# A change to a kernel

A Trainium2 kernel in raw Bass. Each change is traced through the code before it is run; then its result is given, and at the end why.

## The inputs

From the reference program:

~~~python
kernel_name = 'mk_early_fusion_d1_tok_img1024_r4_b2ac00'
~~~

The reference program's inputs, by name, type and shape:

~~~text
x: float32 [8, 256, 64, 2]
txt: float32 [8, 128, 256]
L0_tok_log_dt: float32 [256]
L0_tok_inv_A_real: float32 [256, 64]
L0_tok_A_imag: float32 [256, 64]
L0_tok_B_ri: float32 [256, 64, 2]
L0_attn_W_k: float32 [256, 256]
L0_attn_W_v: float32 [256, 256]
L0_attn_W_q: float32 [256, 256]
L0_ffn_router_w: float32 [8, 256]
L0_ffn_experts_bias: float32 [8]
L0_ffn_w1: float32 [8, 256, 512]
L0_ffn_w3: float32 [8, 256, 512]
L0_ffn_w2: float32 [8, 512, 256]
L0_ffn_sw1: float32 [1, 256, 512]
L0_ffn_sw3: float32 [1, 256, 512]
L0_ffn_sw2: float32 [1, 512, 256]
~~~

## The kernel

This version passes the check below. Parts that the changes do not touch are left out, as marked.

~~~python
from contextlib import ExitStack
import concourse.bass as bass
from concourse import mybir
from concourse.alu_op_type import AluOpType as ALU
F32 = mybir.dt.float32
F32R = mybir.dt.float32r
I32 = mybir.dt.int32
ACT = mybir.ActivationFunctionType
AX_X = mybir.AxisListType.X
P = 128
LN_EPS = 1e-5
NORM_EPS = 1e-6
def early_fusion_kernel(nc, x, txt, log_dt, inv_A_real, A_imag, B_ri, W_k, W_v, W_q,
                        router_w, experts_bias, w1, w3, w2, sw1, sw3, sw2, out):
    T, H, N, _ = x.shape
    TXT = txt.shape[1]
    D = txt.shape[2]
    HH = H // P
    BT = (H + TXT) // P
    G = T * BT
    BLK = 8
    NB = D // BLK
    E, HID = router_w.shape[0], w1.shape[2]
    KF = D // P
    KH = HID // P
    BQ = 32
    AP_ = D // BQ
    CA = T * AP_
    NS = 2 * G + E - 1
    LATE = G - 2 * BT
    CG = G // 2
    CH = 16
    NCH = P // CH
    NG = NCH // 2
    CW = P // NG
    with ExitStack() as ctx:
        def sb(name, shape, dt=F32, c=ctx):
            return c.enter_context(nc.sbuf_tensor(name, shape, dt))
        def ps(name, shape, c=ctx):
            return c.enter_context(nc.psum_tensor(name, shape, F32))
        def sem(name):
            return ctx.enter_context(nc.semaphore(name))
        rows_mem = ExitStack()
        wT = sb("wT", [P, KF, 3 * D], c=rows_mem)
        X = sb("X", [P, G, D], c=rows_mem)
        sg = sb("sg", [P, HID], c=rows_mem)
        rows_mem.close()
        W1h = sb("W1h", [P, E * KF * HID], F32R)
# ... lines 49 to 85 left out
        Q = sb("Q", [P, 2, P, BQ + 1], c=ssm)
# ... lines 87 to 90 left out
        Z = sb("Z", [P, BQ, P], c=ssm)
        ssm.close()
        scan = ExitStack()
        KVQ = sb("KVQ", [P, G, 3, D], c=scan)
        S = sb("S", [P, BT, NB, BLK, BLK], c=scan)
# ... lines 96 to 100 left out
        NN = BT * NB
# ... lines 102 to 114 left out
        EW = 2 * KF * HID
        we_mem = ExitStack()
        WE = sb("WE", [P, E * EW], c=we_mem)
        we_mem.close()
        WEl = sb("WEl", [P, E * EW], F32R)
        EV = KH * D
        raw_mem = ExitStack()
        W2 = sb("W2", [P, E * EV], c=raw_mem)
        raw_mem.close()
        W2l = sb("W2l", [P, E * EV], F32R)
        wslot = sb("wslot", [P, NS])
        gidx = sb("gidx", [P, NS])
# ... lines 127 to 132 left out
        M = sb("M", [P, 2, G, E], c=route_mem)
# ... lines 134 to 153 left out
        xTe = sb("xTe", [P, 2, KF, P])
        sge = sb("sge", [P, 2, HID])
        ae = aa[:, 0:2].rearrange("p r k n -> p r (k n)")
        aTe = sb("aTe", [P, 2, 2, KH, P], F32R)
        ysc = sb("ysc", [P, 2, D])
        W2h = sb("W2h", [P, E * EV], F32R)
        xn2_rows = nc.dram_tensor("xn2_rows", (G * P, D), F32).ap()
        row_sums = nc.dram_tensor("row_sums", (G * P + P, D), F32).ap()
# ... lines 162 to 174 left out
        pq = ps("pq", [P, 512])
        pg = ps("pg", [P, HID])
        pu = ps("pu", [P, HID])
        pa = ps("pa", [P, KH, P])
        py = ps("py", [P, 512])
        names = []
        names += """ld_a ld_c0 ld_c1 ld_b ld_w ld_r ld_txt ld_sh ld_dt ld_bias""".split()
        names += """id0 ident_ready ta_done tc_done tw_done tr_done exp_done b2_done wt_copied
                    rwt_copied dve_ssm pool_ssm dc_ready q_pool_in q_dve qi_ready w_in wr_ready wi_ready
                    ssm_sum z_copied zt_done xa_copied xd_copied st1_done var1 sd1 rstd1_done""".split()
        names += """xn1_ready t1_done xt1_ready proj_done kvq_ready ksq_ready n2_ready root_ready
                    eps_added rn_ready kn_ready xs_copied nv_one var2_ready mean2_ready a1_done a2_done
                    a3_done outer_ready u_ready tanh_done o_ready half_ready sq_ready sl_ready h1_ready
                    x2_ready st2_done mv2_ready xn2_ready t2_done xt2_ready logit_done gs_done gu_done
                    sg_ready m_done y_done y_added logit_ready""".split()
        names += """stored xn2_st0 xn2_st1 xn2_st2 ld_we ld_w2 tables_ready route masks_ready counts_done
                    exp2_done slots_ready onehot_ready place_ready onehot_used tabs_ready sums_set
                    gather_turn scatter_turn gcol_ready scol_ready gathered0 gathered1 ysc_ready
                    scattered te_done xte_ready g_done sge_ready u_done ae_ready ate_done ate_ready atl_ready w1_high w1_low xtl_ready w2_high w2_low
                    ye_done""".split()
        s = {n: sem(n) for n in names}
        block = ctx.enter_context(nc.Block())
        def w1_parts(c):
            return (slice(2 * c * KF * HID, 2 * (c + 1) * KF * HID),
                    lambda W: W[:, 2 * c * EW:2 * (c + 1) * EW].rearrange("p (e n) -> p e n", e=2)[:, :, 0:KF * HID])
        xv = X[:, :, :].rearrange("p (c q) (a b) -> p c q a b", q=BT, b=BQ)
        AHEAD, LAST_LAG = 2 * BT, 7
        def run_experts(eng, step):
            for n in range(4):
                step(n, n % 2)
            with eng.Fori(2, NS // 2 - 1) as h:
                for r in range(2):
                    step(2 * h + r, r, h)
            for n in range(NS // 2 * 2 - 2, NS + 1):
                step(n, n % 2)
        def run(eng, step):
            lo, hi = 3 * BT, G - 2 * BT
            for g in range(lo):
                step(g, lambda lag, g=g: 0 <= g - lag < G)
            with eng.Fori(lo // BT, hi // BT) as t:
                for bt in range(BT):
                    step(t * BT + bt, lambda lag: True, bt, t)
            for g in range(hi, G + LAST_LAG):
                step(g, lambda lag, g=g: 0 <= g - lag < G)
        def late(i):
            return isinstance(i, int) and i >= LATE
        @block.sync
        def _(sp):
# ... lines 223 to 235 left out
            def load_expert(e):
                for k, w in enumerate((w1, w3)):
                    sp.dma_start(WE[:, e * EW + k * KF * HID:e * EW + (k + 1) * KF * HID].rearrange(
                        "p (k n) -> p k n", n=HID), w[e].rearrange("(k p) n -> p k n", p=P)
                        ).then_inc(s["ld_we"], 16)
            left = [min(-(-(e + 1) * EW // (3 * D)), G) for e in range(E)]
            def step(g, has, bt=None, t=None):
                b = g % BT if bt is None else bt
                if has(5):
                    i = g - 5
                    sp.wait_ge(s["xn2_ready"], i + 1)
                    rows = xn2_rows.rearrange("(g p) d -> p g d", p=P)[:, ix(i), :]
                    sp.dma_start(rows, xn2[:, (b - 5) % BT][:, None, :]).then_inc(s[f"xn2_st{(b - 5) % BT}"], 16)
                if t is None and g >= G - 2 * BT:
                    for e in range(E):
                        if left[e] < G - 1 and max(left[e], G - 2 * BT) == g:
                            sp.wait_ge(s["o_ready"], left[e])
                            load_expert(e)
            run(sp, step)
            sp.wait_ge(s["o_ready"], G)
            for e in range(E):
                if left[e] >= G - 1:
                    load_expert(e)
            for e in range(E):
                sp.dma_start(W2[:, e * EV:(e + 1) * EV].rearrange("p (k n) -> p k n", n=D),
                             w2[e].rearrange("(k p) n -> p k n", p=P)).then_inc(s["ld_w2"], 16)
            for lo, hi in ((0, LATE), (LATE, G - 1), (G - 1, G)):
                sp.wait_ge(s["y_added"], hi)
                sp.dma_start(row_sums[lo * P:hi * P].rearrange("(g p) d -> p g d", p=P), X[:, lo:hi]
                             ).then_inc(s["sums_set"], 16)
            sp.wait_ge(s["scattered"], 16 * NS)
            sp.dma_start(out.rearrange("t r d -> (t r) d"), row_sums[0:G * P]).then_inc(s["stored"], 16)
            sp.wait_ge(s["stored"], 16)
        @block.gpsimd
        def _(pool):
            pool.memset(ident[:], 0.0).then_inc(s["id0"], 1)
            pool.wait_ge(s["id0"], 1)
            pool.affine_select(out=ident[:], in_=ident[:], compare_op=ALU.not_equal, fill=1.0, base=0,
                               pattern=[[-1, P]], channel_multiplier=1).then_inc(s["ident_ready"], 1)
            pool.memset(ones[:], 1.0).then_inc(s["tables_ready"], 1)
            pool.wait_ge(s["tables_ready"], 1)
            pool.affine_select(out=tri[:], in_=ones[:], compare_op=ALU.is_gt, fill=0.0, base=0,
                               pattern=[[1, P]], channel_multiplier=-1).then_inc(s["tables_ready"], 1)
            for table, pattern, base, per_row in ((iota, [[1, P]], 0, 0), (row1, [[P, G]], 1, 1),
                                                  (pad1, [[0, 1]], G * P + 1, 1), (steps, [[P, G]], 0, 0),
# ... lines 281 to 285 left out
            for gr in range(NG):
                cs = slice(gr * CW, (gr + 1) * CW)
                for k, (A, (m, w)) in enumerate(levels):
                    level = gr * len(levels) + k
                    pool.wait_ge(s["q_pool_in"], level + 1)
                    if k == 0 and gr > 0:
# ... lines 292 to 301 left out
                pool.wait_ge(s["dc_ready"], 2 * gr + 2)
                pool.wait_ge(s["q_pool_in"], (gr + 1) * len(levels) + 1)
                pool.wait_ge(s["qi_ready"], (gr + 1) * len(levels))
                for j in (2 * gr, 2 * gr + 1):
                    sl_ = slice(j * CH, (j + 1) * CH)
                    d = Dc[:, 1, sl_, :, None].to_broadcast([P, CH, T, AP_])
                    pp = Pw[:, 0, sl_, None, :].to_broadcast([P, CH, T, AP_])
# ... lines 309 to 341 left out
            def kn(i, b, ti):
                if b == 0:
                    pool.wait_ge(s["rn_ready"], ti + 1)
                k = KVQ[:, ix(i), 0].rearrange("p a (n j) -> p (a n) j", j=BLK)
                pool.tensor_tensor(k, k, rn[:, b * NB:(b + 1) * NB, None].to_broadcast([P, NB, BLK]), ALU.mult
                                   ).then_inc(s["kn_ready"], 1)
# ... lines 348 to 350 left out
            for j in range(0, 2 * G, CG):
                k, g, c = j // G, j % G, j // CG
                pool.wait_ge(s["onehot_ready"], c + 1)
                if c >= 2:
                    pool.wait_ge(s["onehot_used"], c - 1)
                for w, by in enumerate((row1[:, g:g + CG, None], wt[:, k, g:g + CG, None])):
                    pool.tensor_tensor(B1[:, c % 2, :, w], eq[:, c % 2], by.to_broadcast([P, CG, NS]), ALU.mult
                                       ).then_inc(s["place_ready"], 1)
            def gather(n, r):
                pool.wait_ge(s["gcol_ready"], n + 1)
                if gt(n, 1):
                    pool.wait_ge(s["te_done"], n - 1)
                pool.sem_inc(s["gather_turn"], 1)
                pool.indirect_dma_start(out=xg[:, r], out_offset=None, in_=xn2_rows,
                                        in_offset=bass.IndirectOffsetOnAxis(ap=gcol[r][:], axis=0)
                                        ).then_inc(s[f"gathered{r}"], 16)
            for i in range(BT):
                pool.wait_ge(s[f"xn2_st{i}"], 16 * (G // BT))
            gather(0, 0)
            gather(1, 1)
            def expert(n, r, h=None):
                if not isinstance(n, int) or n + 2 < NS:
                    gather(n + 2, r)
                if 1 <= n <= NS if isinstance(n, int) else True:
                    pool.wait_ge(s["ysc_ready"], n)
                    pool.wait_ge(s["scol_ready"], n)
                    if gt(n, 1):
                        pool.wait_ge(s["scattered"], 16 * (n - 1))
                    else:
                        pool.wait_ge(s["sums_set"], 48)
                    pool.sem_inc(s["scatter_turn"], 1)
                    pool.indirect_dma_start(
                        out=row_sums, out_offset=bass.IndirectOffsetOnAxis(ap=scol[1 - r][:], axis=0),
                        in_=ysc[:, 1 - r], in_offset=None, compute_op=ALU.add).then_inc(s["scattered"], 16)
            run_experts(pool, expert)
        @block.scalar
        def _(act):
            act.dma_start(inB[:], B_ri.rearrange("(q p) n r -> p q n r", p=P)).then_inc(s["ld_b"], 16)
            for i, w in enumerate((W_k, W_v, W_q)):
                act.dma_start(wraw[:, i], w.rearrange("(k p) f -> p k f", p=P)).then_inc(s["ld_w"], 16)
            act.dma_start(rraw[:], router_w).then_inc(s["ld_r"], 16)
            act.dma_start(biasb[:], experts_bias.rearrange("(a e) -> a e", a=1).to_broadcast([P, E])
                          ).then_inc(s["ld_bias"], 16)
            act.wait_ge(s["ld_dt"], 16 * HH)
            act.activation(dt[:], dt[:], ACT.Exp).then_inc(s["exp_done"], 1)
# ... lines 396 to 401 left out
            act.activation(wT[:].rearrange("p k (w o) -> p k w o", w=3), pW[:, :, :].rearrange(
                "p w (k o) -> p k w o", k=KF), ACT.Copy).then_inc(s["wt_copied"], 1)
            act.wait_ge(s["tr_done"], 1)
            act.activation(rwT[:], pA[:, 0, 0:KF * E].rearrange("p (k e) -> p k e", k=KF), ACT.Copy
                           ).then_inc(s["rwt_copied"], 1)
            for j in range(NCH):
                act.wait_ge(s["ssm_sum"], j + 1)
                act.activation(Z[:, :, j * CH:(j + 1) * CH].rearrange("p b h -> p h b"), pZ[:, j % 2], ACT.Copy
                               ).then_inc(s["z_copied"], 1)
            for j in range(BQ // 4):
                act.wait_ge(s["zt_done"], j + 1)
                act.activation(x_slot(xv, 0, j), pX[:, j % 2, :, 0], ACT.Copy).then_inc(s["xa_copied"], 1)
            act.wait_ge(s["var1"], 1)
            act.activation(rstd1[:, 0:AHEAD], rstd1[:, 0:AHEAD], ACT.Sqrt).then_inc(s["sd1"], 1)
            def front(i):
                act.wait_ge(s["t1_done"], i + 1)
                if gt(i, 0):
                    act.wait_ge(s["proj_done"], i)
                act.activation(xT1[:], tp[:, 0].rearrange("p (k n) -> p k n", k=KF), ACT.Copy
                               ).then_inc(s["xt1_ready"], 1)
            def front2(i, kv=pkv, qq=pq):
                act.wait_ge(s["proj_done"], i + 1)
                kvq = KVQ[:, ix(i)].rearrange("p a w d -> p (a w) d")
                act.activation(kvq[:, 0:2], kv[:].rearrange("p (w d) -> p w d", w=2), ACT.Copy
                               ).then_inc(s["kvq_ready"], 1)
                act.activation(kvq[:, 2], qq[:, 0:D], ACT.Copy).then_inc(s["kvq_ready"], 1)
                if gt(i, 0):
                    act.wait_ge(s["n2_ready"], i)
                act.activation(ksq[:].rearrange("p n j -> p (n j)"), kv[:, 0:D], ACT.Square
                               ).then_inc(s["ksq_ready"], 1)
            def root(n):
                act.wait_ge(s["n2_ready"], min(n * BT + BT, G) if isinstance(n, int) else n * BT + BT)
                if gt(n, 0):
                    act.wait_ge(s["rn_ready"], n)
                act.activation(sd[:], nv[:], ACT.Sqrt).then_inc(s["root_ready"], 1)
# ... lines 437 to 446 left out
            def state(g, b):
                act.wait_ge(s["u_ready"], g + 1)
                act.activation(S[:, b], S[:, b], ACT.Tanh).then_inc(s["tanh_done"], 1)
            def step(g, has, bt=None, t=None):
# ... lines 451 to 459 left out
                if has(6):
                    i = g - 6
                    act.wait_ge(s["t2_done"], i + 1)
                    if gt(i, 0) and not late(i):
                        act.wait_ge(s["gu_done"], i)
                    act.activation(xT2 if not late(i) else xTl[:, i - LATE], tp[:, 1].rearrange("p (k n) -> p k n", k=KF), ACT.Copy
                                   ).then_inc(s["xt2_ready"], 1)
                if has(3):
                    act.wait_ge(s["x2_ready"], g - 2)
                    act.activation(X[:, ix(g - 3)].rearrange("p a d -> p (a d)"), xs[:, (b - 3) % BT], ACT.Copy
                                   ).then_inc(s["xs_copied"], 1)
                if has(-AHEAD):
                    front2(g + AHEAD)
                if has(0) and gt(g, BT - 1):
                    state(g, b)
                if has(1):
                    c = (b - 1) % BT
                    act.wait_ge(s["sq_ready"], g)
                    if gt(g, BT):
                        act.wait_ge(s["x2_ready"], g - BT)
                    act.activation(sl[:, c], Sq[:, c], ACT.Silu).then_inc(s["sl_ready"], 1)
                if has(6) and not late(g - 6):
                    i = g - 6
                    act.wait_ge(s["gs_done"], i + 1)
                    if gt(i, 0):
                        act.wait_ge(s["m_done"], i)
                    act.activation(sg[:], pg[:], ACT.Silu).then_inc(s["sg_ready"], 1)
            run(act, step)
            def w1_high(c):
                o, i = w1_parts(c)
                act.activation(W1h[:, o].rearrange("p (e n) -> p e n", e=2), i(WE), ACT.Copy
                               ).then_inc(s["w1_high"], 1)
            for i in range(LATE, G + 1):
                if LATE + 2 < i < G:
                    act.wait_ge(s["ld_we"], 16 * 2 * E)
                    act.wait_ge(s["proj_done"], G)
                    act.wait_ge(s["sums_set"], 16)
                    w1_high(i - LATE - 3)
                if i < G:
                    act.wait_ge(s["gs_done"], i + 1)
                    act.wait_ge(s["m_done"], i)
                    act.activation(sg[:], pg[:], ACT.Silu).then_inc(s["sg_ready"], 1)
                if i == LATE + 1:
                    act.wait_ge(s["masks_ready"], 2)
                    act.activation(wt[:, 1], den2[:], ACT.Exp).then_inc(s["exp2_done"], 1)
            act.wait_ge(s["ld_w2"], 16 * E)
            act.wait_ge(s["onehot_used"], 2 * G // CG)
            for c in range(E // 2):
                q = slice(2 * c * EV, 2 * (c + 1) * EV)
                act.activation(W2h[:, q], W2[:, q], ACT.Copy).then_inc(s["w2_high"], 1)
            act.wait_ge(s["y_added"], G)
            act.wait_ge(s["sums_set"], 48)
            w1_high(E // 2 - 1)
            def turned(n, r):
                turned_rows = (pkv, pq)[r][:, 0:D].rearrange("p (k n) -> p k n", k=KF)
                act.wait_ge(s["te_done"], n + 1)
                if gt(n, 1):
                    act.wait_ge(s["u_done"], n - 1)
                    act.wait_ge(s["xtl_ready"], n - 1)
                act.activation(xTr[:, r, 0], turned_rows, ACT.Copy).then_inc(s["xte_ready"], 1)
                act.activation(xTe[:, r], turned_rows, ACT.Copy).then_inc(s["xte_ready"], 1)
            turned(0, 0)
            def expert(n, r, h=None):
                if not isinstance(n, int) or n < NS:
                    act.wait_ge(s["g_done"], n + 1)
                    if gt(n, 1):
                        act.wait_ge(s["ae_ready"], n - 1)
                    act.activation(sge[:, r], pg[:], ACT.Silu).then_inc(s["sge_ready"], 1)
                if 1 <= n <= NS if isinstance(n, int) else True:
                    act.wait_ge(s["ate_done"], n)
                    if gt(n, 2):
                        act.wait_ge(s["ye_done"], n - 2)
                    act.activation(aTe[:, 1 - r, 0], pa[:], ACT.Copy).then_inc(s["ate_ready"], 1)
                if not isinstance(n, int) or n + 1 < NS:
                    turned(n + 1, 1 - r)
            run_experts(act, expert)
        @block.vector
        def _(dve):
            chain = [0]
            def link(ins):
                chain[0] += 1
                ins.then_inc(s["dve_ssm"], 1)
                dve.wait_ge(s["dve_ssm"], chain[0])
# ... lines 543 to 565 left out
            for gr in range(NG):
                cs = slice(gr * CW, (gr + 1) * CW)
                for k, (A, (m, w)) in enumerate(levels):
                    level = gr * len(levels) + k
                    if k == 0 and gr > 0:
                        dve.wait_ge(s["wi_ready"], 2 * gr)
# ... lines 572 to 584 left out
                    link(dve.tensor_tensor(A[:, 0, cs, m + 1:m + 1 + w], qt[:, 0, 0:CW, 0:w], qt[:, 1, 0:CW, 0:w],
                                           ALU.subtract))
                    if k + 1 == len(levels) or levels[k + 1][0] is A:
                        dve.wait_ge(s["qi_ready"], level + 1)
                        dve.engine_nop().then_inc(s["q_pool_in"], 1)
                if gr == 0:
                    dve.wait_ge(s["tc_done"], 1)
                for o, (re, im) in enumerate(((0, 1), (1, 2))):
                    d2 = [B2[:, i, cs, None].to_broadcast([P, CW, T]) for i in (re, im)]
                    link(dve.tensor_tensor(Dc[:, o, cs], cr[:, 0, cs], d2[0], ALU.mult))
# ... lines 595 to 597 left out
                for j in (2 * gr, 2 * gr + 1):
                    sl_ = slice(j * CH, (j + 1) * CH)
                    d = [Dc[:, r, sl_, :, None].to_broadcast([P, CH, T, AP_]) for r in range(2)]
                    pp = [Pw[:, r, sl_, None, :].to_broadcast([P, CH, T, AP_]) for r in range(2)]
# ... lines 602 to 618 left out
            def statistics(tiles):
                for g in tiles:
                    if g % BT < BT - 1:
                        dve.bn_stats(st1[:, g], X[:, g]).then_inc(s["st1_done"], 1)
                        counted[0] += 1
                dve.wait_ge(s["st1_done"], counted[0])
                for g in tiles:
                    dve.bn_aggr(mv1[:, g], st1[:, g]).then_inc(s["st1_done"], 1)
                    counted[0] += 1
                dve.wait_ge(s["st1_done"], counted[0])
                dve.tensor_scalar(rstd1[:, tiles[0]:tiles[-1] + 1], mv1[:, tiles[0]:tiles[-1] + 1, 1], LN_EPS, None,
                                  ALU.add).then_inc(s["var1"], 1)
# ... lines 631 to 634 left out
            def rows(i, b):
                if gt(i, BT - 1):
                    dve.wait_ge(s["t1_done"], i - BT + 1)
                dve.tensor_scalar(xn1[:, b], X[:, ix(i)].rearrange("p a d -> p (a d)"),
                                  mv1[:, ix(i), 0:1].rearrange("p a b -> p (a b)"), rstd1[:, ix(i)],
                                  ALU.subtract, ALU.mult).then_inc(s["xn1_ready"], 1)
            def norm(i, b):
                dve.wait_ge(s["ksq_ready"], i + 1)
                dve.tensor_reduce(nv[:, b * NB:(b + 1) * NB], ksq[:], AX_X, ALU.add).then_inc(s["n2_ready"], 1)
            def roots(n):
                dve.wait_ge(s["root_ready"], n + 1)
                if gt(n, 0):
                    dve.wait_ge(s["kn_ready"], min(n * BT, G) if isinstance(n, int) else n * BT)
                dve.tensor_scalar(sd[:, 0:NN], sd[:, 0:NN], NORM_EPS, None, ALU.add).then_inc(s["eps_added"], 1)
                dve.wait_ge(s["eps_added"], n + 1)
                dve.reciprocal(rn[:], sd[:]).then_inc(s["rn_ready"], 1)
# ... lines 651 to 663 left out
            def read(i, b):
                k = KVQ[:, ix(i), 0].rearrange("p a (n j) -> p (a n) j", j=BLK)
                dve.wait_ge(s["kn_ready"], i + 1)
                dve.wait_ge(s["tanh_done"], i - BT + 1)
                dve.tensor_tensor(tmp[:, b], S[:, b], k[:, :, None, :].to_broadcast([P, NB, BLK, BLK]), ALU.mult
                                  ).then_inc(s["a1_done"], 1)
            def step(g, has, bt=None, t=None):
# ... lines 671 to 698 left out
                if has(0) and gt(g, BT - 1):
                    kvq = KVQ[:, ix(g)].rearrange("p a w d -> p (a w) d")
                    k = kvq[:, 0].rearrange("p (n j) -> p n j", j=BLK)[:, :, None, :].to_broadcast([P, NB, BLK, BLK])
                    dve.wait_ge(s["a2_done"], g - BT + 1)
                    dve.tensor_tensor(dl[:], kvq[:, 1], pR[:, 0:D], ALU.subtract).then_inc(s["a3_done"], 1)
                if has(0) and gt(g, BT - 1):
                    dve.wait_ge(s["a3_done"], g - BT + 1)
# ... lines 706 to 715 left out
                if has(7):
                    dve.wait_ge(s["logit_done"], g - 6)
                    if gt(g, 7):
                        dve.wait_ge(s["y_done"], min(g - 7, LATE) if t is None else g - 7)
                    dve.tensor_tensor(logits[:, ix(g - 7)].rearrange("p a e -> p (a e)"), py[:, D:D + E], biasb[:],
                                      ALU.add).then_inc(s["logit_ready"], 1)
                if has(8) and not late(g - 8):
                    i = g - 8
                    xr = X[:, ix(i)].rearrange("p a d -> p (a d)")
                    dve.wait_ge(s["y_done"], i + 1)
                    dve.tensor_tensor(xr, xr, py[:, 0:D], ALU.add).then_inc(s["y_added"], 1)
                if has(-5):
                    if b == 1:
# ... lines 729 to 766 left out
            def shared(i):
                if i < G:
                    dve.wait_ge(s["sg_ready"], i + 1)
                    dve.wait_ge(s["gu_done"], i + 1)
                    dve.wait_ge(s["y_done"], i - BT + 1)
                    dve.tensor_tensor(aa[:, i % BT].rearrange("p k n -> p (k n)"), sg[:], pu[:], ALU.mult
                                      ).then_inc(s["m_done"], 1)
                if i > LATE:
                    dve.wait_ge(s["y_done"], i)
                    dve.tensor_tensor(X[:, i - 1], X[:, i - 1], py[:, 0:D], ALU.add).then_inc(s["y_added"], 1)
            def then(ins):
                links[0] += 1
                ins.then_inc(s["route"], 1)
                dve.wait_ge(s["route"], links[0])
# ... lines 781 to 791 left out
            dve.tensor_tensor(Mc[:], M[:, 0], M[:, 1], ALU.add).then_inc(s["masks_ready"], 1)
            dve.tensor_tensor(den2[:], top[:, 1], top[:, 0], ALU.subtract).then_inc(s["masks_ready"], 1)
            shared(LATE)
            tot = pq[:, 0:G * E].rearrange("p (g e) -> p g e", e=E)
            before = pkv[:, 0:G * E].rearrange("p (g e) -> p g e", e=E)
# ... lines 797 to 799 left out
            while d < G:
                dve.tensor_copy(cnt[:, 1 - c, 0:d], cnt[:, c, 0:d])
                then(dve.tensor_tensor(cnt[:, 1 - c, d:], cnt[:, c, d:], cnt[:, c, 0:G - d], ALU.add))
                c, d = 1 - c, 2 * d
            dve.tensor_tensor(pos[:], cnt[:, c], tot, ALU.subtract).then_inc(s["route"], 1)
            links[0] += 1
            shared(LATE + 1)
            then(dve.tensor_tensor(over[:], cnt[:, c, G - 1, :, None].to_broadcast([P, E, G]),
                                   steps[:, None, :].to_broadcast([P, E, G]), ALU.is_gt))
# ... lines 809 to 815 left out
            ce = c
            then(dve.tensor_tensor(ends[:, 2], ends[:, c], ends[:, 2], ALU.subtract))
            then(dve.scalar_tensor_tensor(out=pos[:], in0=ends[:, 2, None, :].to_broadcast(full), scalar=float(P),
                                          in1=pos[:], op0=ALU.mult, op1=ALU.add))
# ... lines 820 to 824 left out
            then(dve.tensor_scalar(sloti[:, 2], sloti[:, 0], P - 1, None, ALU.bitwise_and))
            dve.tensor_copy(slotf[:], sloti[:, 1:3]).then_inc(s["slots_ready"], 1)
            dve.wait_ge(s["slots_ready"], 1)
            shared(LATE + 2)
            dve.wait_ge(s["exp2_done"], 1)
            then(dve.tensor_scalar(den2[:], wt[:, 1], 1.0, None, ALU.add))
            then(dve.reciprocal(wt[:, 0], den2[:]))
# ... lines 832 to 834 left out
            for j in range(0, 2 * G, CG):
                k, g = j // G, j % G
                c = j // CG
                if c == 2:
                    shared(LATE + 3)
                if c >= 2:
                    dve.wait_ge(s["place_ready"], 2 * c - 2)
                dve.tensor_tensor(eq[:, c % 2], slotf[:, 0, k, g:g + CG, None].to_broadcast([P, CG, NS]),
                                  iota[:, None, 0:NS].to_broadcast([P, CG, NS]), ALU.is_equal
                                  ).then_inc(s["onehot_ready"], 1)
                dve.tensor_tensor(A1[:, j:j + CG], slotf[:, 1, k, g:g + CG, None].to_broadcast([P, CG, P]),
                                  iota[:, None, :].to_broadcast([P, CG, P]), ALU.is_equal
                                  ).then_inc(s["slots_ready"], 1)
            then(dve.tensor_tensor(e_lt[:], ends[0:1, ce, None, :].to_broadcast([1, NS, E]),
                                   iota[0:1, 0:NS, None].to_broadcast([1, NS, E]), ALU.is_le))
            then(dve.tensor_reduce(e_f[:], e_lt[:], AX_X, ALU.add))
            dve.tensor_scalar(etab[:], e_f[:], float(E - 1), None, ALU.min).then_inc(s["tabs_ready"], 1)
            shared(LATE + 4)
            pa_ = pR
            dve.wait_ge(s["onehot_used"], 2 * G // CG)
            dve.tensor_copy(wslot[:], pa_[:, NS:2 * NS]).then_inc(s["tabs_ready"], 1)
            dve.tensor_scalar(gidx[:], pa_[:, 0:NS], -1.0, 0.0, ALU.add, ALU.max).then_inc(s["tabs_ready"], 1)
            then(dve.tensor_scalar(sidx[:], pa_[:, 0:NS], 0.0, pad1[:], ALU.is_equal, ALU.mult))
            then(dve.tensor_tensor(sidx[:], sidx[:], pa_[:, 0:NS], ALU.add))
            dve.tensor_scalar(sidx[:], sidx[:], -1.0, None, ALU.add).then_inc(s["tabs_ready"], 1)
            dve.wait_ge(s["tabs_ready"], 4)
            for r in range(2):
                dve.tensor_copy(gcol[r][:], gidx[:, r:r + 1]).then_inc(s["gcol_ready"], 1)
            def w1_low(c):
                o, i = w1_parts(c)
                dve.wait_ge(s["w1_high"], c + 1)
                dve.tensor_tensor(i(WEl), i(WE), W1h[:, o].rearrange("p (e n) -> p e n", e=2), ALU.subtract
                                  ).then_inc(s["w1_low"], 1)
            def rows_low(n, r):
                dve.wait_ge(s["xte_ready"], 2 * n + 2)
                dve.tensor_tensor(xTr[:, r, 1], xTe[:, r], xTr[:, r, 0], ALU.subtract).then_inc(s["xtl_ready"], 1)
            def low_part(c):
                q = slice(2 * c * EV, 2 * (c + 1) * EV)
                dve.wait_ge(s["w2_high"], c + 1)
                dve.tensor_tensor(W2l[:, q], W2[:, q], W2h[:, q], ALU.subtract).then_inc(s["w2_low"], 1)
            shared(LATE + 5)
            w1_low(0)
            w1_low(1)
            shared(LATE + 6)
            w1_low(2)
            low_part(0)
            rows_low(0, 0)
            for c in range(1, E // 2):
                low_part(c)
            w1_low(E // 2 - 1)
            def expert(n, r, h=None):
                if not isinstance(n, int) or n + 2 < NS:
                    dve.wait_ge(s[f"gathered{r}"], 16 * (n // 2 + 1 if isinstance(n, int) else h + 1))
                    dve.wait_ge(s["tabs_ready"], 4)
                    dve.tensor_copy(gcol[r][:], gidx[:, ix(n + 2)]).then_inc(s["gcol_ready"], 1)
                if 1 <= n <= NS if isinstance(n, int) else True:
                    if gt(n, 2):
                        dve.wait_ge(s["scattered"], 16 * (n - 2))
                    dve.wait_ge(s["tabs_ready"], 4)
                    dve.tensor_copy(scol[1 - r][:], sidx[:, ix(n - 1)]).then_inc(s["scol_ready"], 1)
                if 1 <= n <= NS if isinstance(n, int) else True:
                    dve.wait_ge(s["ate_ready"], n)
                    if gt(n, 2):
                        dve.wait_ge(s["ye_done"], n - 2)
                    dve.tensor_tensor(aTe[:, 1 - r, 1], pa[:], aTe[:, 1 - r, 0], ALU.subtract
                                      ).then_inc(s["atl_ready"], 1)
                if not isinstance(n, int) or n + 1 < NS:
                    if gt(n, 1):
                        dve.wait_ge(s["g_done"], n)
                    rows_low(n + 1, 1 - r)
                if not isinstance(n, int) or n < NS:
                    if gt(n, 1):
                        dve.wait_ge(s["ate_done"], n - 1)
                    dve.wait_ge(s["sge_ready"], n + 1)
                    dve.wait_ge(s["u_done"], n + 1)
                    dve.tensor_tensor(ae[:, r], sge[:, r], pu[:], ALU.mult).then_inc(s["ae_ready"], 1)
                if 1 <= n <= NS if isinstance(n, int) else True:
                    dve.wait_ge(s["ye_done"], n)
                    dve.tensor_scalar(ysc[:, 1 - r], (py, pR)[r][:, 0:D], wslot[:, ix(n - 1)], None, ALU.mult
                                      ).then_inc(s["ysc_ready"], 1)
            run_experts(dve, expert)
        @block.tensor
        def _(pe):
# ... lines 918 to 920 left out
            bv = inB[:].rearrange("p q n r -> p r q n")
            for i, src in enumerate((inA[:], inI[:], bv[:, 0], bv[:, 1])):
                mm = pe.transpose(pA[:, i], src, ident[:])
            mm.then_inc(s["ta_done"], 1)
# ... lines 925 to 968 left out
            def turn1(i, b):
                pe.wait_ge(s["xn1_ready"], i + 1)
                if gt(i, 0):
                    pe.wait_ge(s["xt1_ready"], i)
                if gt(i, 2 * AHEAD):
                    pe.wait_ge(s["xt2_ready"], i - 2 * AHEAD)
                for k in range(KF):
                    mm = pe.transpose(tp[:, 0, k * P:(k + 1) * P], xn1[:, b, k * P:(k + 1) * P], ident[:])
                mm.then_inc(s["t1_done"], 1)
            def project(i, kv=pkv, qq=pq, behind=0):
                pe.wait_ge(s["xt1_ready"], i + 1)
                if gt(i, behind):
                    pe.wait_ge(s["kvq_ready"], 2 * (i - behind))
                    pe.wait_ge(s["ksq_ready"], i - behind)
                for k in range(KF):
                    pe.matmul(kv[:], xT1[:, k], wT[:, k, 0:2 * D], start=(k == 0), stop=(k == KF - 1))
                    mm = pe.matmul(qq[:, 0:D], xT1[:, k], wT[:, k, 2 * D:3 * D], start=(k == 0), stop=(k == KF - 1))
                mm.then_inc(s["proj_done"], 1)
# ... lines 987 to 990 left out
            def read_sum(i, b):
                pe.wait_ge(s["a1_done"], i - BT + 1)
                if gt(i, BT):
                    pe.wait_ge(s["a3_done"], i - BT)
                for jj in range(BLK):
                    mm = pe.matmul(pR[:, 0:D], ident[:], tmp[:, b, :, :, jj], start=(jj == 0), stop=(jj == BLK - 1))
                mm.then_inc(s["a2_done"], 1)
            def hidden(dst, w, xt):
                for c in range(KH):
                    for k in range(KF):
                        mm = pe.matmul(dst[:, c * P:(c + 1) * P], sW13[:, w, k, c * P:(c + 1) * P], xt[:, k],
                                       start=(k == 0), stop=(k == KF - 1))
                return mm
            def step(g, has, bt=None, t=None):
# ... lines 1005 to 1007 left out
                if has(8) and not late(g - 8):
                    i = g - 8
                    pe.wait_ge(s["m_done"], i + 1)
                    if gt(i, 0):
                        pe.wait_ge(s["y_added"], i)
                    pe.wait_ge(s["logit_ready"], i + 1)
                    for k in range(KH):
# ... lines 1015 to 1029 left out
                if has(6):
                    i = g - 6
                    pe.wait_ge(s["xt2_ready"], i + 1)
                    xt = xTl[:, i - LATE] if late(i) else xT2
                    if gt(i, 0):
                        pe.wait_ge(s["logit_ready"], i)
                        if not late(i):
                            pe.wait_ge(s["sg_ready"], i)
                    if has(8):
                        pe.wait_ge(s["y_added"], min(i - 1, LATE) if t is None else i - 1)
                    for k in range(KF):
                        mm = pe.matmul(py[:, D:D + E], xt[:, k], rwT[:, k], start=(k == 0), stop=(k == KF - 1))
# ... lines 1042 to 1049 left out
            def counts():
                pe.wait_ge(s["masks_ready"], 1)
                m = Mc[:].rearrange("p g e -> p (g e)")
                pe.matmul(pkv[:, 0:G * E], tri[:], m, start=True, stop=True)
                pe.matmul(pq[:, 0:G * E], ones[:], m, start=True, stop=True).then_inc(s["counts_done"], 1)
            def fill_slots(c):
                pe.wait_ge(s["slots_ready"], c + 2)
                pe.wait_ge(s["place_ready"], 2 * c + 2)
                for j in range(CG):
                    i = c * CG + j
                    mm = pe.matmul(pR[:, 0:2 * NS], A1[:, i], B1[:, c % 2, j].rearrange("p w n -> p (w n)"),
                                   start=(i == 0), stop=(i == 2 * G - 1))
                mm.then_inc(s["onehot_used"], 1)
            for i in range(LATE, G + 1):
                if i < G:
                    pe.wait_ge(s["sg_ready"], i)
                    hidden(pg, 0, xTl[:, i - LATE]).then_inc(s["gs_done"], 1)
                if i == LATE + 1:
                    counts()
                if i < G:
                    pe.wait_ge(s["m_done"], i)
                    hidden(pu, 1, xTl[:, i - LATE]).then_inc(s["gu_done"], 1)
                if i > LATE:
                    pe.wait_ge(s["m_done"], i)
                    pe.wait_ge(s["y_added"], i - 1)
                    pe.wait_ge(s["logit_ready"], G)
                    for k in range(KH):
                        mm = pe.matmul(py[:, 0:D], aa[:, (i - 1) % BT, k], sW2[:, k], start=(k == 0), stop=(k == KH - 1))
                    mm.then_inc(s["y_done"], 1)
                if i in (LATE + 3, LATE + 4):
                    fill_slots(2 * (i - LATE - 3))
                    fill_slots(2 * (i - LATE - 3) + 1)
            pe.wait_ge(s["tabs_ready"], 4)
            def turn(n, r, h):
                pe.wait_ge(s[f"gathered{r}"], 16 * (n // 2 + 1 if isinstance(n, int) else h + 1))
                if gt(n, 1):
                    pe.wait_ge(s["xte_ready"], 2 * n - 2)
                for k in range(KF):
                    mm = pe.transpose((pkv, pq)[r][:, k * P:(k + 1) * P], xg[:, r, k * P:(k + 1) * P], ident[:])
                mm.then_inc(s["te_done"], 1)
            turn(0, 0, 0)
            expert_reg = [pe.alloc_register(f"expert_reg{r}") for r in range(2)]
            def load_expert(n, r):
                pe.reg_load(expert_reg[r], etab[0:1, ix(n)])
            def expert_of(r):
                return pe.snap(expert_reg[r], min_val=0, max_val=E - 1)
            load_expert(0, 0)
            def expert(n, r, h=None):
                now = not isinstance(n, int) or n < NS
                last = 1 <= n <= NS if isinstance(n, int) else True
                if now:
                    chosen = expert_of(r)
                    w, w_h = chosen * EW, chosen * (KF * HID)
                    pe.wait_ge(s["xtl_ready"], n + 1)
                    if n == 0 if isinstance(n, int) else False:
                        pe.wait_ge(s["w1_low"], E // 2)
                    if gt(n, 0):
                        pe.wait_ge(s["sge_ready"], n)
                    for k in range(KF):
                        high, low = W1h[:, bass.ds(w_h + k * HID, HID)], WEl[:, bass.ds(w + k * HID, HID)]
                        for i, (x_part, w_part) in enumerate(((0, high), (1, high), (0, low))):
                            mm = pe.matmul(pg[:], xTr[:, r, x_part, k], w_part,
                                           start=(k == 0 and i == 0), stop=(k == KF - 1 and i == 2))
                    mm.then_inc(s["g_done"], 1)
                if last:
                    pe.wait_ge(s["ae_ready"], n)
                    if gt(n, 1):
                        pe.wait_ge(s["atl_ready"], n - 1)
                    for k in range(KH):
                        mm = pe.transpose(pa[:, k], ae[:, 1 - r, k * P:(k + 1) * P], ident[:])
                    mm.then_inc(s["ate_done"], 1)
                if not isinstance(n, int) or n + 1 < NS:
                    turn(n + 1, 1 - r, None if h is None else h + r)
                if now:
                    for k in range(KF):
                        mm = pe.matmul(pu[:], xTe[:, r, k], WE[:, bass.ds(w + (KF + k) * HID, HID)],
                                       start=(k == 0), stop=(k == KF - 1))
                    mm.then_inc(s["u_done"], 1)
                if last:
                    w = expert_of(1 - r) * EV
                if not isinstance(n, int) or n + 1 < NS:
                    load_expert(n + 1, 1 - r)
                if last:
                    pe.wait_ge(s["atl_ready"], n)
                    if n == 1 if isinstance(n, int) else False:
                        pe.wait_ge(s["w2_low"], E // 2)
                    if gt(n, 2):
                        pe.wait_ge(s["ysc_ready"], n - 2)
                    for k in range(KH):
                        v = bass.ds(w + k * D, D)
                        for i, (x_part, w_part) in enumerate(((0, W2h), (0, W2l), (1, W2h))):
                            mm = pe.matmul((py, pR)[r][:, 0:D], aTe[:, 1 - r, x_part, k], w_part[:, v],
                                           start=(k == 0 and i == 0), stop=(k == KH - 1 and i == 2))
                    mm.then_inc(s["ye_done"], 1)
            run_experts(pe, expert)
def ix(i):
    return bass.ds(i, 1)
def gt(i, n):
    return not isinstance(i, int) or i > n
def doublings(Q, Pw, BQ, AP_):
    m = 1
    while m < BQ:
        yield Q, (m, m)
        m *= 2
    m = 1
    while m < AP_ - 1:
        yield Pw, (m, min(m, AP_ - 1 - m))
        m *= 2
def x_slot(xv, q, j):
    return xv[:, :, q, :, 4 * j:4 * j + 4].rearrange("p c a b -> p b c a")
def xv_txt(X, BT):
    return X[:, :, :].rearrange("p (t q) d -> p t q d", q=BT)[:, :, BT - 1, :]
_INS = ['x', 'txt', 'L0_tok_log_dt', 'L0_tok_inv_A_real', 'L0_tok_A_imag', 'L0_tok_B_ri', 'L0_attn_W_k',
        'L0_attn_W_v', 'L0_attn_W_q', 'L0_ffn_router_w', 'L0_ffn_experts_bias', 'L0_ffn_w1', 'L0_ffn_w3',
        'L0_ffn_w2', 'L0_ffn_sw1', 'L0_ffn_sw3', 'L0_ffn_sw2']
_OUTS = [((8, 384, 256), 'float32')]
def kernel(**inputs):
# ... lines 1167 to 1172 left out
    for name in _INS:
        a = _np.ascontiguousarray(inputs[name])
        arrays[f"in_{name}_dram"] = a
        args.append(nc.dram_tensor(f"in_{name}_dram", a.shape, _mybir.dt.from_np(a.dtype), kind="ExternalInput").ap())
    for i, (shape, dtype) in enumerate(_OUTS):
        dt = _mybir.dt.from_np(_np.dtype(dtype))
        args.append(nc.dram_tensor(f"out_{i}_dram", shape, dt, kind="ExternalOutput").ap())
# ... lines 1180 to 1183 left out
~~~

## The check

Each version is built for the chip and then run in the instruction-level simulator with its race detector on. The run must end, and the outputs must be finite and agree with the reference within bounds. A version can fail by a data race, a semaphore race, a deadlock, NaN or inf, wrong values, a read of memory that it has not written, or a refusal by the build. The simulator fills memory that was never written with NaN and refuses most reads of bytes that still belong to an earlier tile.

## Change 1, to the kernel above

~~~diff
--- before.py
+++ after.py
@@ -194,9 +194,11 @@
                     ye_done""".split()
         s = {n: sem(n) for n in names}
         block = ctx.enter_context(nc.Block())
-        def w1_parts(c):
-            return (slice(2 * c * KF * HID, 2 * (c + 1) * KF * HID),
-                    lambda W: W[:, 2 * c * EW:2 * (c + 1) * EW].rearrange("p (e n) -> p e n", e=2)[:, :, 0:KF * HID])
+        W1_GROUPS = [(e, 2) for e in range(0, E - 2, 2)] + [(E - 2, 1), (E - 1, 1)]
+        def w1_high_of(e, m):
+            return W1h[:, e * KF * HID:(e + m) * KF * HID].rearrange("p (e n) -> p e n", e=m)
+        def w1_of(W, e, m):
+            return W[:, e * EW:(e + m) * EW].rearrange("p (e n) -> p e n", e=m)[:, :, 0:KF * HID]
         xv = X[:, :, :].rearrange("p (c q) (a b) -> p c q a b", q=BT, b=BQ)
         AHEAD, LAST_LAG = 2 * BT, 7
         def run_experts(eng, step):
@@ -259,7 +261,7 @@
             for e in range(E):
                 sp.dma_start(W2[:, e * EV:(e + 1) * EV].rearrange("p (k n) -> p k n", n=D),
                              w2[e].rearrange("(k p) n -> p k n", p=P)).then_inc(s["ld_w2"], 16)
-            for lo, hi in ((0, LATE), (LATE, G - 1), (G - 1, G)):
+            for lo, hi in ((0, LATE), (LATE, G - 2), (G - 2, G)):
                 sp.wait_ge(s["y_added"], hi)
                 sp.dma_start(row_sums[lo * P:hi * P].rearrange("(g p) d -> p g d", p=P), X[:, lo:hi]
                              ).then_inc(s["sums_set"], 16)
@@ -368,6 +370,10 @@
                 pool.wait_ge(s[f"xn2_st{i}"], 16 * (G // BT))
             gather(0, 0)
             gather(1, 1)
+            for c in range(1, E // 2 - 1):
+                q = slice(2 * c * EV, 2 * (c + 1) * EV)
+                pool.wait_ge(s["w2_high"], c + 1)
+                pool.tensor_tensor(W2l[:, q], W2[:, q], W2h[:, q], ALU.subtract).then_inc(s["w2_low"], 1)
             def expert(n, r, h=None):
                 if not isinstance(n, int) or n + 2 < NS:
                     gather(n + 2, r)
@@ -486,15 +492,15 @@
                     act.activation(sg[:], pg[:], ACT.Silu).then_inc(s["sg_ready"], 1)
             run(act, step)
             def w1_high(c):
-                o, i = w1_parts(c)
-                act.activation(W1h[:, o].rearrange("p (e n) -> p e n", e=2), i(WE), ACT.Copy
+                act.activation(w1_high_of(*W1_GROUPS[c]), w1_of(WE, *W1_GROUPS[c]), ACT.Copy
                                ).then_inc(s["w1_high"], 1)
             for i in range(LATE, G + 1):
-                if LATE + 2 < i < G:
+                if i == LATE + 4:
                     act.wait_ge(s["ld_we"], 16 * 2 * E)
                     act.wait_ge(s["proj_done"], G)
                     act.wait_ge(s["sums_set"], 16)
-                    w1_high(i - LATE - 3)
+                    for c in range(len(W1_GROUPS) - 2):
+                        w1_high(c)
                 if i < G:
                     act.wait_ge(s["gs_done"], i + 1)
                     act.wait_ge(s["m_done"], i)
@@ -507,9 +513,8 @@
             for c in range(E // 2):
                 q = slice(2 * c * EV, 2 * (c + 1) * EV)
                 act.activation(W2h[:, q], W2[:, q], ACT.Copy).then_inc(s["w2_high"], 1)
-            act.wait_ge(s["y_added"], G)
-            act.wait_ge(s["sums_set"], 48)
-            w1_high(E // 2 - 1)
+            act.wait_ge(s["sums_set"], 32)
+            w1_high(len(W1_GROUPS) - 2)
             def turned(n, r):
                 turned_rows = (pkv, pq)[r][:, 0:D].rearrange("p (k n) -> p k n", k=KF)
                 act.wait_ge(s["te_done"], n + 1)
@@ -519,6 +524,8 @@
                 act.activation(xTr[:, r, 0], turned_rows, ACT.Copy).then_inc(s["xte_ready"], 1)
                 act.activation(xTe[:, r], turned_rows, ACT.Copy).then_inc(s["xte_ready"], 1)
             turned(0, 0)
+            act.wait_ge(s["sums_set"], 48)
+            w1_high(len(W1_GROUPS) - 1)
             def expert(n, r, h=None):
                 if not isinstance(n, int) or n < NS:
                     act.wait_ge(s["g_done"], n + 1)
@@ -850,6 +857,12 @@
             then(dve.tensor_reduce(e_f[:], e_lt[:], AX_X, ALU.add))
             dve.tensor_scalar(etab[:], e_f[:], float(E - 1), None, ALU.min).then_inc(s["tabs_ready"], 1)
             shared(LATE + 4)
+            def w1_low(c):
+                dve.wait_ge(s["w1_high"], c + 1)
+                dve.tensor_tensor(w1_of(WEl, *W1_GROUPS[c]), w1_of(WE, *W1_GROUPS[c]), w1_high_of(*W1_GROUPS[c]),
+                                  ALU.subtract).then_inc(s["w1_low"], 1)
+            w1_low(0)
+            w1_low(1)
             pa_ = pR
             dve.wait_ge(s["onehot_used"], 2 * G // CG)
             dve.tensor_copy(wslot[:], pa_[:, NS:2 * NS]).then_inc(s["tabs_ready"], 1)
@@ -860,11 +873,6 @@
             dve.wait_ge(s["tabs_ready"], 4)
             for r in range(2):
                 dve.tensor_copy(gcol[r][:], gidx[:, r:r + 1]).then_inc(s["gcol_ready"], 1)
-            def w1_low(c):
-                o, i = w1_parts(c)
-                dve.wait_ge(s["w1_high"], c + 1)
-                dve.tensor_tensor(i(WEl), i(WE), W1h[:, o].rearrange("p (e n) -> p e n", e=2), ALU.subtract
-                                  ).then_inc(s["w1_low"], 1)
             def rows_low(n, r):
                 dve.wait_ge(s["xte_ready"], 2 * n + 2)
                 dve.tensor_tensor(xTr[:, r, 1], xTe[:, r], xTr[:, r, 0], ALU.subtract).then_inc(s["xtl_ready"], 1)
@@ -873,15 +881,13 @@
                 dve.wait_ge(s["w2_high"], c + 1)
                 dve.tensor_tensor(W2l[:, q], W2[:, q], W2h[:, q], ALU.subtract).then_inc(s["w2_low"], 1)
             shared(LATE + 5)
-            w1_low(0)
-            w1_low(1)
+            w1_low(2)
             shared(LATE + 6)
-            w1_low(2)
             low_part(0)
+            w1_low(3)
             rows_low(0, 0)
-            for c in range(1, E // 2):
-                low_part(c)
-            w1_low(E // 2 - 1)
+            w1_low(4)
+            low_part(E // 2 - 1)
             def expert(n, r, h=None):
                 if not isinstance(n, int) or n + 2 < NS:
                     dve.wait_ge(s[f"gathered{r}"], 16 * (n // 2 + 1 if isinstance(n, int) else h + 1))
@@ -1102,7 +1108,7 @@
                     w, w_h = chosen * EW, chosen * (KF * HID)
                     pe.wait_ge(s["xtl_ready"], n + 1)
                     if n == 0 if isinstance(n, int) else False:
-                        pe.wait_ge(s["w1_low"], E // 2)
+                        pe.wait_ge(s["w1_low"], len(W1_GROUPS))
                     if gt(n, 0):
                         pe.wait_ge(s["sge_ready"], n)
                     for k in range(KF):
~~~

### Trace

1. The diff, hunk by hunk.
 - `w1_parts` becomes `W1_GROUPS`, `w1_high_of` and `w1_of`: the slices of W1h, WE and WEl, with two one-expert groups at the end.
 - sp: the row-sum chunks become (0, LATE), (LATE, G-2), (G-2, G); X, row_sums, `sums_set`, `y_added`.
 - pool: `W2l` for c = 1 .. E//2-2, with `w2_high` and `w2_low`.
 - act: all groups but the last two are copied at i == LATE+4. The group before last waits `sums_set` 32. The last follows `turned(0, 0)` and waits 48. The `y_added` G wait is removed.
 - dve: `w1_low(0)` and `w1_low(1)` move ahead of the wslot copy; `w1_low(2..4)` and `low_part(0)`, `low_part(E//2-1)` are re-placed.
 - pe: the n == 0 wait becomes `len(W1_GROUPS)`.

2. Numbers. The output (8, 384, 256) gives T = 8, BT = 3, G = 24, D = 256, KF = 2, LATE = 18. The vector queue calls `w1_low(0)` to `w1_low(4)`, which matches five groups if E = 8: (0,2), (2,2), (4,2), (6,1), (7,1). The input list gives E = 8 and HID = 512, and a HID of 512 fits `pg` in one PSUM bank. Then wT takes 6144 B, X 24576 B and sg 2048 B, together 32768 B. W1h takes 8*2*512*4 = 32768 B, and the closed `rows_mem` puts it over exactly these.

3. Which X rows does each group overwrite? Expert e of W1h starts at 4096e, and X row g at 6144 + 1024g.
 - Group 0 covers bytes 0-8191: wT and rows 0-1.
 - Groups 1 and 2 cover rows 2-9 and 10-17.
 - Group 3 covers 24576-28671: rows 18-21.
 - Group 4 covers rows 22, 23 and sg.
 The chunks (0,18), (18,22), (22,24) match these borders, so waits of 16, 32 and 48 are meant to say that DMA 1, 2 and 3 have read their rows.

4. Pool's new `pool.tensor_tensor(W2l[:, q], W2[:, q], W2h[:, q], ALU.subtract)`. All operands are in SBUF, which GpSimd may use. W2l sits on W2's bytes, and each element is written at the place it is read. For c = 1, 2 the wait is `w2_high` 2 and 3, and act raises it once per copy in order, so W2h is written. `w2_low` receives two increments from pool (c = 1, 2) and two from dve (0, 3). Its only printed wait is pe's `E // 2` = 4, the full total, so no mixture can meet it early.

5. Can pool's waits close a cycle? gather(0,0) and gather(1,1) are issued before them, so `te_done` 1 does not depend on the subtractions. `w2_high` needs `ld_w2` and `onehot_used` 4. The latter needs `place_ready`, which pool raised earlier. No cycle.

6. Can dve's earlier `w1_low(0)` block? It waits `w1_high` 1, which act raises at i == 22 before its `sg` of that trip. shared(22) stands just before and itself waits `sg_ready` 23, which act raises after the three copies. So the waits for 1 and 2 are already met. At i == 22 act needs `sums_set` 16, hence `y_added` 18, which the rows up to 17 supply. No wait there goes back to a later dve instruction.

7. The wait `act.wait_ge(s["sums_set"], 16)` now comes one trip later, and DMA 2 now needs only `y_added` 22. Can DMA 2's increments fill the 16? `y_added` 22 is raised at the end of shared(22), and shared(22) begins with `dve.wait_ge(s["sg_ready"], i + 1)`, that is 23. Act raises 23 only after the wait for 16 at i == 22. DMA 2 is therefore issued after that wait has passed. This one is safe.

8. The same question for `act.wait_ge(s["sums_set"], 32)`: is DMA 3 held back until it has passed? DMA 3 is issued after `sp.wait_ge(s["y_added"], 24)`. The order on sp is wait 22, DMA 2, wait 24, DMA 3, and nothing there waits for DMA 2 to complete.
 - `y_added` 24 comes from shared(24), which waits `y_done` 24.
 - pe raises `y_done` 24 after `m_done` 24 and `y_added` 23.
 - `m_done` 24 comes from shared(23), which needs `sg_ready` 24, from act at i == 23.
 - Between shared(23) and shared(24) dve runs `w1_low(2)`, which waits `w1_high` 3, raised at i == 22.
 Act's wait for 32 lies after the loop, after `ld_w2`, `onehot_used` and the four W2h copies. Nothing in the chain to DMA 3 needs an act instruction after the `sg` of i == 23.

9. So DMA 3 may be in flight with DMA 2 on one semaphore while act waits for 32. The Trainium skill's DMA page states that a DMA's sixteen engine completions arrive independently, that completion is not FIFO per issuing engine, and that with two DMAs on one semaphore a wait can be filled by the later one's early increments. With DMA 1 at 16, DMA 2 at 10 and DMA 3 at 6, the wait for 32 is met while DMA 2 is still reading rows 18-21. `w1_high(3)` would then write W1h over those rows. Does another wait cover it? The replaced lines waited `y_added` G and then `sums_set` 48, the total of all three; at this place both are gone.

10. The last group waits 48, the total, so it cannot be mixed. It covers sg as well, whose last reader raises `m_done` 24 ahead of `y_added` 24 and DMA 3. Pool's scatter also waits 48.

11. The tail of the order: dve runs `w1_low(3)` (needs `w1_high` 4), `rows_low(0, 0)` (needs `turned(0, 0)`), then `w1_low(4)` (needs `w1_high` 5, which act raises after `turned(0, 0)`). Act's order is the same, so there is no cycle. pe waits for five `w1_low` increments, all from dve, and five are issued.

12. Weighing. No wait cycle was found, and the regions and totals agree. The fault is the wait for 32 on `sums_set`, which increments of DMA 2 and DMA 3 can both meet. The missing order holds on every schedule, even one where DMA 2 happens to finish first. The overwrite of X rows under DMA 2 follows from it and would be met after it. The forecast is a semaphore race on `sums_set`.

Verdict before the run: it fails with a semaphore race (chance of passing: 14 in 100).

### Result

The version failed with a semaphore race.

~~~text
SemaphoreRace: SP (I-171) increments semaphore 194:sums_set from 32 to 48 and is not ordered after Activation (I-1426)'s wait for it >= 32, which can be met by SP (I-169) (incremented it to 32) and also by this update: on hardware the wait may pass after either.
~~~

## Trying a fix

Step 9 found this fault. SP (I-171) is the third row-sum DMA, for `(G - 2, G)`, raising `sums_set` from 32 to 48; SP (I-169) is the second, reaching 32. Activation (I-1426) is the wait before `w1_high(len(W1_GROUPS) - 2)`. The repair orders the third DMA after the second's completion.

~~~diff
--- before.py
+++ after.py
@@ -264,4 +264,6 @@
             for lo, hi in ((0, LATE), (LATE, G - 2), (G - 2, G)):
                 sp.wait_ge(s["y_added"], hi)
+                if hi == G:
+                    sp.wait_ge(s["sums_set"], 32)
                 sp.dma_start(row_sums[lo * P:hi * P].rearrange("(g p) d -> p g d", p=P), X[:, lo:hi]
                              ).then_inc(s["sums_set"], 16)
~~~

An increment ordered after all those that a wait for at least a count counts cannot race with it, and `sp` now issues the third DMA only at 32. The wait for 16 stays safe through `sg_ready` 23, and 48 is the total. The new wait needs only DMAs already issued, so no cycle arises. The remaining risk is a fault hidden behind the first, such as the shared `w2_low` count, the float32r subtraction on `pool`, or an overlap in the left-out allocations. Chance of passing: 88 in 100.

The patched version passed the check.

The run confirms that the patched version passes the check, and it was not run on a chip. The patch cures the fault: the third row-sum DMA is issued only once the second has completed. It gives up the overlap of these two DMAs and keeps the rest of the change. No run tested the change's other hunks alone.

## Why change 1 failed

The rule is that, where a wait for at least a count counts DMA increments, an increment which it did not count is safe only when it is ordered after the wait or after the increments that it counted. Before the change act waited there for `y_added` G and 48, the full total.

A chip can be harmed: `w1_high(3)` may overwrite X rows 18 to 21 while the second DMA still reads them, which would corrupt `row_sums` (not run).

The trace in hindsight. Steps 8 and 9 decided it, and both hold. The byte ranges of step 3 agree on a recount. E = 8 and HID = 512 in step 2 follow from the printed input shapes, and the five `w1_low` calls, the bank limit and the matching totals agree with them.

To carry over. When a wait for at least the full total of several DMAs on one semaphore is lowered to a partial total, check that the next DMA on that semaphore is issued either after the wait has passed or after the DMAs that the wait counts have completed. One of the two is enough; with neither, its engine increments can fill the count.
